# A change to a kernel

A Trainium2 kernel in raw Bass. Each change is traced through the code before it is run; then its result is given, and at the end why.

## The inputs

From the reference program:

~~~python
kernel_name = 'mk_xattn_ffn_d1_seqx_r4_ad2f57'
~~~

The reference program's inputs, by name, type and shape:

~~~text
x: float32 [4, 512, 512]
ctx_2048: float32 [4, 512, 512]
L0_xattn_Wq: float32 [512, 512]
L0_xattn_bq: float32 [512]
L0_xattn_Wkv: float32 [512, 1024]
L0_xattn_bkv: float32 [1024]
L0_xattn_Wp: float32 [512, 512]
L0_xattn_bp: float32 [512]
L0_ffn_router_w: float32 [32, 512]
L0_ffn_expert_bias: float32 [32]
L0_ffn_gate_w: float32 [32, 256, 512]
L0_ffn_up_w: float32 [32, 256, 512]
L0_ffn_down_w: float32 [32, 512, 256]
L0_ffn_shared_gate_w: float32 [256, 512]
L0_ffn_shared_up_w: float32 [256, 512]
L0_ffn_shared_down_w: float32 [512, 256]
~~~

## The kernel

This version passes the check below. Parts that the changes do not touch are left out, as marked.

~~~python
import math
from contextlib import ExitStack
import concourse.bass as bass
from concourse import mybir
F32 = mybir.dt.float32
BF16 = mybir.dt.bfloat16
F16 = mybir.dt.float16
I32 = mybir.dt.int32
U32 = mybir.dt.uint32
I8 = mybir.dt.int8
U8 = mybir.dt.uint8
U16 = mybir.dt.uint16
# ... lines 13 to 15 left out
P = 128
ROUND = 1.5 * 2.0 ** 23
def attention_and_experts(nc, x, ctx_in, wq, wkv, wp, biases, bv, router, ebias, moe_w, out):
    T, D = x.shape
    TK = ctx_in.shape[0]
    DC = D // P
    HD = 32
    H = D // HD
    TT = T // P
    KT = TK // P
    GK = KT // DC
    E = router.shape[1] // DC
    I = D // 2
    TOP = 4
    EW = moe_w.shape[2]
    HALF = TK // 2
    LAG = 7
    BEHIND = 3
    OUT_AT = (9, 10, 11, 13, 14)
    NS = 4
    SURE = T * TOP // P
    RT = SURE + E
    NT = RT + 8
    RING = 8
# ... lines 40 to 47 stand in the diff
    LN255 = math.log(255.0)
    EPS = 1e-5
    PAIR = 2 * H
    xn2_dram = nc.dram_tensor("xn2_dram", (T, D + E), F32, kind="Internal").ap()
    gated_dram = nc.dram_tensor("gated_dram", (T, D), F32, kind="Internal").ap()
    xn_dram = nc.dram_tensor("xn_dram", (T, D), F32, kind="Internal").ap()
    with ExitStack() as es:
        def sb(name, shape, dt):
            return es.enter_context(nc.sbuf_tensor(name, shape, dt))
        psS = [es.enter_context(nc.psum_tensor(f"psS{c}", [P, HALF], F32)) for c in range(2)]
        psAV = [es.enter_context(nc.psum_tensor(f"psAV{c}", [P, D], F32)) for c in range(2)]
        psT = es.enter_context(nc.psum_tensor("psT", [P, D], F32))
        psP = es.enter_context(nc.psum_tensor("psP", [P, D], F32))
        ident = sb("ident", [P, P], F32)
# ... lines 62 to 64 left out
        logits = sb("logits", [P, TT, E], F32)
# ... lines 66 to 78 left out
        def cut(words, dt=F32):
# ... lines 80 to 107 left out
        Z = [cut(H) for _ in range(2)]
# ... lines 109 to 123 left out
        gate_w = [mem[:, at[0] - (2 - c) * D:at[0] - (1 - c) * D] for c in range(2)]
# ... lines 125 to 134 left out
        pb = [cut(TK // 2, BF16).rearrange("p (j b q) -> p j b q", b=2, q=P) for _ in range(NS)]
# ... lines 136 to 141 left out
        p8 = [cut(TK // 4, U8) for _ in range(NS)]
        pT = [cut(TK // 4, U16) for _ in range(NS)]
        xn2T = cut(D).rearrange("p (c t) -> p c t", c=DC)
        qT = [qT0, cut(H * P // 2, BF16).rearrange("p (h q) -> p h q", h=H)]
        gate_w = gate_w + [cut(D), xt]
        assert at[0] <= WORDS - H * P // 2 and 2 * I == D
        at[0] = 0
        MU = 4
        shared_w = cut(EW)
        xg = [cut(D + E) for _ in range(MU)]
        xT = [cut(D).rearrange("p (c t) -> p c t", c=DC) for _ in range(2)]
        gu = [cut(2 * I) for _ in range(2)]
        sg = [cut(I) for _ in range(2)]
        hid = [cut(I) for _ in range(2)]
        hT = [cut(I).rearrange("p (c t) -> p c t", c=I // P) for _ in range(2)]
        y_all = cut(MU * D)
        y = [y_all[:, l * D:(l + 1) * D] for l in range(MU)]
        assert at[0] <= 12 * TK // 2
        absl, ex, u, lnu, inv, score, sel, full, prod, share = (
            cut(TT * E).rearrange("p (t e) -> p t e", t=TT) for _ in range(10))
        onehot = [cut(TT * E).rearrange("p (t e) -> p t e", t=TT) for _ in range(TOP)]
# ... lines 163 to 165 left out
        topf = cut(TT * TOP).rearrange("p (t k) -> p t k", t=TT)
        slotf, slot_n = (cut(TOP * TT).rearrange("p (k t) -> p k t", k=TOP) for _ in range(2))
# ... lines 168 to 200 left out
        bankT = psT[:]
        bankE = (psS[0][:, 0:I], psS[0][:, D:D + I])
        bankH = psP[:, 0:I]
        bankG = (psS[0][:, 0:D], psS[0][:, D:2 * D])
# ... lines 205 to 208 left out
        def sem(name):
            return es.enter_context(nc.semaphore(name))
# ... lines 211 to 214 left out
        av_done = sem("av_done")
# ... lines 216 to 226 left out
        gu_mm = sem("gu_mm")
        gu_ready = sem("gu_ready")
        hT_ready = sem("hT_ready")
        h_ready = sem("h_ready")
# ... lines 231 to 241 left out
        logits_cp = sem("logits_cp")
        passed = sem("passed")
        probs_ready = sem("probs_ready")
# ... lines 245 to 253 left out
        r_abs = sem("r_abs")
        r_bias = sem("r_bias")
        r_chain = sem("r_chain")
        r_exp = sem("r_exp")
        r_iota = sem("r_iota")
        r_ln = sem("r_ln")
        r_mask = sem("r_mask")
        r_plus = sem("r_plus")
        r_soft = sem("r_soft")
        r_sqrt = sem("r_sqrt")
        router_ev = sem("router_ev")
        router_mm = sem("router_mm")
# ... lines 266 to 268 left out
        tokens_tr = sem("tokens_tr")
# ... lines 270 to 285 left out
        x1_ready = sem("x1_ready")
        x1_stored = sem("x1_stored")
        xT_ready = sem("xT_ready")
# ... lines 289 to 310 left out
        shared_in = sem("shared_in")
# ... lines 312 to 322 left out
        own_in = [sem(f"own_in_{i}") for i in range(MU)]
        probs_moved = [sem(f"probs_moved_{i}") for i in range(NS)]
        queries_moved = [sem(f"queries_moved_{i}") for i in range(2)]
        minus_ready = sem("minus_ready")
        scores_made = [sem(f"scores_made_{i}") for i in range(2)]
        tokens_in = [sem(f"tokens_in_{i}") for i in range(4)]
# ... lines 329 to 334 stand in the diff
        def due(value):
            return not isinstance(value, int) or value > 0
# ... lines 337 to 343 left out
        def within(n):
            return not isinstance(n, int) or 0 <= n < TT * H
# ... lines 346 to 352 left out
        def pe_query(pe, t, stage):
            if not there(t):
                return
            if stage == 0:
                pe.wait_ge(xn_in, 16 * (t + 1))
                if due(t - 3):
                    pe.wait_ge(router_ev, t - 3)
# ... lines 360 to 366 left out
            else:
                c = stage - 1
                if c == 0:
# ... lines 370 to 372 left out
                    if due(t - 3):
                        pe.wait_ge(logits_cp, t - 3)
# ... lines 375 to 398 left out
        def pe_route(pe, t, stage):
# ... lines 400 to 407 left out
            else:
                pe.wait_ge(router_ev, t + 1)
# ... lines 410 to 413 left out
                last.then_inc(router_mm, 1)
        def pe_step(pe, tt, l):
# ... lines 416 to 429 left out
            if not isinstance(n, int) or 0 <= n - LAG < TT * H:
                ho, slot, bank = (h - LAG) % H, (l - LAG) % NS, psAV[p if h >= LAG else 1 - p]
# ... lines 432 to 438 stand in the diff
                    pe.wait_ge(early_out, t - 2)
                for b in range(KT):
                    last = nc.tensor.matmul(bank[:, ho * HD:(ho + 1) * HD], pb[slot][:, b // 2, b % 2, :],
                                            v[:, b, ho * HD:(ho + 1) * HD], start=(b == 0), stop=(b == KT - 1))
                last.then_inc(av_done, 1)
            if within(n - 1):
# ... lines 445 to 447 left out
                scores(1, n - 1, p if h else 1 - p, (h - 1) % H)
# ... lines 449 to 460 left out
            if h < DC and gated(t):
                if h == 0:
                    if isinstance(t, int) and t == 3:
                        pe.wait_ge(gate_w_in, 16 * DC)
                    pe.wait_ge(x1_ready, t - 1)
                    pe.wait_ge(router_ev, t - 2)
                last = nc.tensor.matmul(psAV[p][:], xn2T[:, h, :], gate_w[h], start=(h == 0), stop=(h == DC - 1))
                if h == DC - 1:
                    last.then_inc(early_mm, 1)
        def act_step(act, tt, l):
            n, p, h = PAIR * tt + l, l // H, l % H
            t = 2 * tt + p
            if h == 11 and there(t - 2):
                if due(t - 1):
# ... lines 475 to 480 stand in the diff
                act.wait_ge(q8_ready, t + 2)
                nc.scalar.activation(qst[:, :, 0:3, :], hv(q8).unsqueeze(2).to_broadcast([P, H, 3, HD]),
# ... lines 483 to 490 left out
            if h == 15 and there(t - 2):
                if due(t - 1):
                    act.wait_ge(router_mm, t - 1)
                nc.scalar.activation(logits[:, t - 2, :] if isinstance(t, int)
                                         else logits[:, bass.ds(t - 2, 1), :].rearrange("p a e -> p (a e)"),
                                         psP[:, 0:E], ACT.Copy).then_inc(logits_cp, 1)
            if h == 0 and there(t + 1):
                act.wait_ge(query_tr, t + 2)
                nc.scalar.activation(xnT.rearrange("p c t -> p (c t)"), psT[:], ACT.Copy).then_inc(query_ev, 1)
            if h == 4 and gated(t):
# ... lines 501 to 503 left out
                nc.scalar.activation(x1, psAV[p][:], ACT.Copy).then_inc(early_out, 1)
            if h == 7 and there(t - 1):
# ... lines 506 to 509 left out
                nc.scalar.activation(anT.rearrange("p c t -> p (c t)"), psT[:], ACT.Copy).then_inc(attn_ev, 1)
            if h == 13 and there(t - 1):
# ... lines 512 to 516 left out
                    act.wait_ge(xn2_ready, t - 1)
# ... lines 518 to 523 stand in the diff
                if due(16 * use):
                    act.wait_ge(probs_moved[slot], 16 * use)
                nc.scalar.activation(p8[slot], S[slot], ACT.Exp, bias=NB[:, slot:slot + 1],
                                         scale=sq[p][:, h:h + 1], accum_out=Z[p][:, h:h + 1]).then_inc(exp_done, 1)
# ... lines 528 to 553 left out
        def dve_step(dve, tt, l):
            n, p, h = PAIR * tt + l, l // H, l % H
            t = 2 * tt + p
            slot, before = l % NS, (l - 1) % NS
            if there(t):
                dve.wait_ge(scores_made[0], n + 1)
                if due(n - NS + 1):
                    dve.wait_ge(exp_done, n - NS + 1)
                if isinstance(n, int) and n < DC:
                    dve.wait_ge(v8_ready, n + 1)
                nc.vector.tensor_scalar(S[slot][:, 0:HALF], psS[0][:], 1.0, None, ALU.mult, ALU.max,
                                            accum_out=M[:, 2 * slot:2 * slot + 1]).then_inc(half_max[0], 1)
            if h == LAG and there(t - 1):
                if due(H * t):
                    dve.wait_ge(av_done, H * t)
# ... lines 569 to 573 left out
                nc.vector.tensor_tensor(hv(an), hv(psAV[1 - p][:]), bc(rz, HD), ALU.mult).then_inc(attn_done, 1)
# ... lines 575 to 584 left out
        def pool_root(pool, k, t):
            if k == 0:
                pool.wait_ge(ln_ag, t + 1)
                apart(pool, t + 1)
                nc.gpsimd.tensor_scalar(ve[k], mv[:, 1:2], EPS, 1.0, ALU.add, ALU.mult).then_inc(ln_root[k], 1)
            else:
                pool.wait_ge(x1_squared, t + 1)
                apart(pool, t + 1)
                nc.gpsimd.tensor_scalar(ve[k], x1_squares, 1.0 / D, EPS, ALU.mult, ALU.add).then_inc(ln_root[k], 1)
# ... lines 594 to 602 left out
        def pool_normal(pool, t, b):
            pool.wait_ge(ln_root[0], 3 * t + 3)
            apart(pool, t + 1)
            nc.gpsimd.tensor_scalar(x_buf[b], x_buf[b], rstd[0], shift[0], ALU.mult, ALU.add).then_inc(xn_ready, 1)
# ... lines 607 to 613 left out
        def pool_spread(pool, t):
            pool.wait_ge(q8_ready, t + 1)
            apart(pool, t + 1)
            nc.gpsimd.tensor_scalar(qst[:, :, 0:3, :], hv(q8).unsqueeze(2).to_broadcast([P, H, 3, HD]),
                                        1.0, 0.0, ALU.mult, ALU.add).then_inc(q_spread, 1)
        def pool_step(pool, tt, l):
            n, p, h = PAIR * tt + l, l // H, l % H
            t = 2 * tt + p
            if there(t):
                slot = l % NS
# ... lines 624 to 628 left out
                if due(n - NS + 1):
                    pool.wait_ge(exp_done, n - NS + 1)
                    apart(pool, n - NS + 1)
                nc.gpsimd.tensor_scalar(NB[:, slot:slot + 1], M[:, 2 * slot + 1:2 * slot + 2],
                                            nsq[p][:, h:h + 1], LN255, ALU.mult, ALU.add).then_inc(bias_ready, 1)
                if isinstance(n, int) and n < DC // 2:
# ... lines 635 to 641 stand in the diff
                pool.wait_ge(probs_moved[slot], 16 * (use + 1))
                apart(pool, 16 * (use + 1))
                if due(m - NS + 1):
                    pool.wait_ge(av_done, m - NS + 1)
                    apart(pool, m - NS + 1)
                if isinstance(m, int) and m == 0:
                    pool.wait_ge(v_moved, 16 * DC)
                nc.gpsimd.tensor_scalar(
                    pb[slot], pT[slot].bitcast(U8).rearrange("p (j q b) -> p j b q", b=2, q=P),
                    1.0, 0.0, ALU.mult, ALU.add).then_inc(probs_ready, 1)
            if h == 15 and there(t - 1):
                if due(t):
                    pool.wait_ge(x1_ready, t)
# ... lines 655 to 658 left out
            if h == 3 and there(t - 2):
# ... lines 660 to 669 left out
                nc.gpsimd.tensor_scalar(xn2, x1, rstd[1], shift[1], ALU.mult, ALU.add).then_inc(xn2_ready, 1)
            if h == 7 and there(t + 1):
                pool_scale(pool, t + 1, 1 - p)
        def rows(ap, t):
            return ap[t * P:(t + 1) * P, :] if isinstance(t, int) else ap[bass.ds(t * P, P), :]
        def sp_ahead(sp, h):
            if h in SHARED_AT:
                piece = SHARED_AT.index(h)
# ... lines 678 to 681 left out
                sp.dma_start(shared_w[:, words], moe_w[E, :, words]).then_inc(shared_in, 16)
            if h == 9:
                for c in range(2):
                    sp.wait_ge(scores_made[c], (TT - 1) * H + 6)
                sp.wait_ge(early_stored, 16 * MU)
                for k in range(MU):
                    sp.dma_start(xg[k][:, 0:D], rows(gated_dram, k)).then_inc(own_in[k], 16)
        def sp_step(sp, tt, l):
            n, p, h = PAIR * tt + l, l // H, l % H
            t = 2 * tt + p
            if h == 3 and there(t + 2):
                sp.wait_ge(query_tr, t + 2)
                apart(sp, t + 2)
                sp.dma_start(xn, rows(xn_dram, t + 2)).then_inc(xn_in, 16)
            if h == 2 and there(t - 1):
# ... lines 697 to 699 left out
                sp.dma_start(xr, rows(x, t - 1)).then_inc(x_again, 16)
            if isinstance(n, int) and n == H + 2:
                for c in range(DC):
                    sp.dma_start(gate_w[c], moe_w[E, :, c * 2 * I:(c + 1) * 2 * I]).then_inc(gate_w_in, 16)
            if h == 6 and gated(t):
                sp.wait_ge(early_out, t - 2)
                apart(sp, t)
                sp.dma_start(rows(gated_dram, t - 3), x1).then_inc(early_stored, 16)
            if h == 5 and there(t - 2):
# ... lines 709 to 711 left out
                sp.dma_start(rows(xn2_dram, t - 2)[:, 0:D], xn2).then_inc(xn2_stored, 16)
            if h == 10 and there(t + 1):
                sp.wait_ge(q_spread, t + 2)
                apart(sp, t + 2)
                if due(H * t):
                    sp.wait_ge(scores_made[1], H * t)
                    apart(sp, H * t)
                sp.dma_start_transpose(qT[1 - p], qst.rearrange("p h j d -> p (h j d)")).then_inc(queries_moved[1 - p], 16)
            if there(t):
                slot, use = l % NS, (PAIR // NS) * tt + l // NS
                sp.wait_ge(exp_done, n + 1)
                apart(sp, n + 1)
                if due(n - NS + 1):
                    sp.wait_ge(probs_ready, n - NS + 1)
                    apart(sp, n - NS + 1)
                sp.dma_start_transpose(pT[slot].rearrange("p (j q) -> p j q", q=P),
                                           p8[slot].bitcast(U16)).then_inc(probs_moved[slot], 16)
                if isinstance(t, int) and t == TT - 1:
                    sp_ahead(sp, h)
            if h == 15 and there(t - 1):
                if due(t):
                    sp.wait_ge(x1_ready, t)
                    apart(sp, t)
                sp.dma_start(rows(out, t - 1), x1).then_inc(x1_stored, 16)
# ... lines 736 to 749 left out
        def pool_constants(pool):
# ... lines 751 to 758 left out
            nc.gpsimd.tensor_copy(count[:], count_i[:]).then_inc(r_iota, 1)
# ... lines 760 to 787 stand in the diff
            if due(k - 1):
                pe.wait_ge(y_ready, k - 1)
            for c in range(I // P):
                last = nc.tensor.matmul(bankY[o], hT[o][:, c, :], w(DC * 2 * I + c * D, D),
# ... lines 792 to 799 stand in the diff
            act.wait_ge(h_tr, k + 1)
            if due(k - 1):
                act.wait_ge(down_mm, k - 1)
            nc.scalar.activation(hT[o].rearrange("p c t -> p (c t)"), bank_of(k, o), ACT.Copy).then_inc(hT_ready, 1)
        def gate_of(k, o):
            return xg[k % MU] if isinstance(k, int) and k < GATED else gu[o]
        def act_silu(act, k, o):
            if isinstance(k, int) and k < GATED:
                act.wait_ge(early_clamped, k + 1)
            else:
                act.wait_ge(gu_ready, k - GATED + 1)
            if due(k - 1):
                act.wait_ge(h_ready, k - 1)
            nc.scalar.activation(sg[o], gate_of(k, o)[:, 0:I], ACT.Silu).then_inc(silu_ready, 1)
        def dve_gate(dve, k, o):
# ... lines 815 to 821 stand in the diff
                dve.wait_ge(h_tr, k - 1)
            nc.vector.tensor_tensor(hid[o], sg[o], gate_of(k, o)[:, I:2 * I], ALU.mult).then_inc(h_ready, 1)
        def shared_weights(at0, n):
            return shared_w[:, at0:at0 + n]
# ... lines 826 to 864 stand in the diff
            pe.wait_ge(r_mask, 2)
# ... lines 866 to 873 left out
        def pe_ends(pe):
            pe.wait_ge(r_ends, 1)
            nc.tensor.transpose(bankX[0:E, E:E + P], ends, ident[:]).then_inc(r_totals, 1)
# ... lines 877 to 880 left out
        def pe_list(pe, j):
            pe.wait_ge(list_made, 3 * j + 3)
            for t in range(TT):
                last = nc.tensor.matmul(bankL, place_hot[j % 2][:, t, :], named[j % 2][:, t, :],
                                        start=(j == 0 and t == 0), stop=(j == TOP - 1 and t == TT - 1))
            last.then_inc(listed, 1)
        def act_early_out(act, k):
            act.wait_ge(down_mm, k + 1)
            if k >= MU:
                act.wait_ge(y_stored[k % MU], 16 * (k // MU))
            nc.scalar.activation(y[k % MU], bankY[k % 2], ACT.Copy).then_inc(y_ready, 1)
        def act_early(act):
            def first(array):
                return array[:, 0:TA, :]
            def rest(array):
                return array[:, TA:TT, :]
# ... lines 897 to 922 stand in the diff
            nc.scalar.activation(rest(ex), rest(absl), ACT.Exp, scale=-1.0).then_inc(r_exp, 1)
            act.wait_ge(r_plus, 2)
# ... lines 925 to 943 stand in the diff
            def then(instruction):
# ... lines 945 to 949 left out
            def gate(k):
                dve_gate(dve, k, k % 2)
            def hidden(k):
                dve_hid(dve, k, k % 2)
            grid_of = count[:, 0:E].unsqueeze(1)
            def soft_first(c, turn):
                dve.wait_ge(r_exp, turn)
                v_.tensor_scalar(u[:, c, :], ex[:, c, :], 1.0, None, ALU.add).then_inc(r_plus, 1)
                dve.wait_ge(r_plus, turn)
                then(v_.tensor_scalar(full[:, c, :], u[:, c, :], -1.0, None, ALU.add))
                then(v_.tensor_tensor(prod[:, c, :], ex[:, c, :], full[:, c, :], ALU.subtract))
                then(v_.reciprocal(inv[:, c, :], u[:, c, :]))
                then(v_.tensor_tensor(prod[:, c, :], prod[:, c, :], inv[:, c, :], ALU.mult))
                then(v_.tensor_scalar(sel[:, c, :], logits[:, c, :], 0.0, None, ALU.max))
            def soft_last(c, turn):
                dve.wait_ge(r_ln, turn)
                then(v_.tensor_tensor(prod[:, c, :], prod[:, c, :], lnu[:, c, :], ALU.add))
                v_.tensor_tensor(full[:, c, :], sel[:, c, :], prod[:, c, :], ALU.add).then_inc(r_soft, 1)
            def choose_first(c, tiles, turn):
                dve.wait_ge(r_sqrt, turn)
                dve.wait_ge(r_bias, 16)
                then(v_.tensor_tensor(sel[:, c, :], score[:, c, :],
                                      ebias_sb[:].unsqueeze(1).to_broadcast([P, len(tiles), E]), ALU.add))
                for t in tiles:
                    last = v_.max(top8[:, t, :], sel[:, t, :])
                then(last)
            def choose_last(c, tiles, between):
                for t in tiles:
                    last = v_.max_index(top8i[:, t, :], top8[:, t, :], sel[:, t, :])
                then(last)
                then(v_.tensor_copy(topf[:, c, :], top8i[:, c, 0:TOP]))
                grid = grid_of.to_broadcast([P, len(tiles), E])
                for j in range(TOP):
                    then(v_.tensor_tensor(onehot[j][:, c, :], grid, topf[:, c, j:j + 1].to_broadcast([P, len(tiles), E]),
                                          ALU.is_equal))
                    if j >= 1:
                        then(v_.tensor_tensor(full[:, c, :], onehot[0][:, c, :] if j == 1 else full[:, c, :],
                                              onehot[j][:, c, :], ALU.add))
# ... lines 988 to 1025 stand in the diff
            then(v_.memset(ones_e, 1.0))
            dve.wait_ge(r_totals, 1)
            then(v_.tensor_scalar(tiles_of, bankX[:, 0:E], 1.0 / P, (P - 1.0) / P - 0.5 + 0.5 / P, ALU.mult, ALU.add))
            then(v_.tensor_scalar(tiles_of, tiles_of, ROUND, ROUND, ALU.add, ALU.subtract))
            v_.tensor_tensor_scan(ends, ones_e, tiles_of, 0.0, ALU.mult, ALU.add).then_inc(r_ends, 1)
# ... lines 1031 to 1049 stand in the diff
            places = count_h[:].unsqueeze(1).to_broadcast([P, TT, P])
            def name_of(j, half):
                if j >= 2:
                    dve.wait_ge(listed, j - 1)
                for t in range(half * TT // 2, (half + 1) * TT // 2):
                    last = v_.tensor_scalar(named[j % 2][:, t, :], count[:, 0:NT], slot_n[:, j, t:t + 1],
                                            token_id[:, t:t + 1], ALU.is_equal, ALU.mult)
                last.then_inc(list_made, 1)
# ... lines 1058 to 1060 left out
                v_.tensor_tensor(place_hot[j % 2], places, slot_i[:, j, :].unsqueeze(2).to_broadcast([P, TT, P]),
                                 ALU.is_equal).then_inc(list_made, 1)
# ... lines 1063 to 1075 stand in the diff
                    then(v_.tensor_copy(ends_col[0:E, :], bankX[0:E, E:E + 1]))
                    v_.tensor_scalar(passed_hot[0:E, :], count[0:E, 0:NT], ends_col[0:E, :], None, ALU.is_ge).then_inc(r_ends, 1)
            dve.wait_ge(listed, TOP)
            then(v_.tensor_scalar(pad_of, bankL, 0.0, 2.0 * T, ALU.is_equal, ALU.mult))
            v_.scalar_tensor_tensor(rows_sb, bankL, -1.0, pad_of, ALU.add, ALU.add).then_inc(rows_ready, 1)
            then(v_.tensor_scalar(extraf, ends[:, E - 1:E], 0.5, -SURE / 2.0 + 0.25, ALU.mult, ALU.add))
            then(v_.tensor_scalar(extraf, extraf, ROUND, ROUND, ALU.add, ALU.subtract))
# ... lines 1083 to 1090 left out
        def load_expert(sp, e, s, piece):
            words = slice(piece * EW // 2, (piece + 1) * EW // 2)
            sp.dma_start(ring[:, s * EW + words.start:s * EW + words.stop], moe_w[e, :, words]).then_inc(expert_in[s], 16)
# ... lines 1094 to 1116 stand in the diff
                sp.wait_ge(expert_in[s], 32)
                sp.sem_inc(expert_there, 1)
            sp.wait_ge(listed, TOP)
            for s in range(FREE_RING, RING):
                for piece in range(2):
                    load_expert(sp, s, s, piece)
        def sp_experts(sp):
            for s in range(FREE_RING, RING):
# ... lines 1125 to 1168 left out
        def pool_gather(pool, l, list_column):
            nc.gpsimd.indirect_dma_start(out=xg[l], out_offset=None, in_=xn2_dram,
                                         in_offset=bass.IndirectOffsetOnAxis(list_column, 0),
                                         bounds_check=T - 1, oob_is_err=False).then_inc(tokens_in[l], 16)
        def pool_add(pool, out_rows, values, landed):
            nc.gpsimd.indirect_dma_start(out=out, out_offset=bass.IndirectOffsetOnAxis(out_rows, 0),
                                         in_=values, in_offset=None, compute_op=ALU.add,
                                         bounds_check=T - 1, oob_is_err=False).then_inc(landed, 16)
        def pool_gather_next(pool, kk, l):
            k = MU * kk + l
            pool.wait_ge(share_kept, k - SHARED + 1)
# ... lines 1180 to 1186 stand in the diff
                apart(pool, k)
                pool_gather(pool, l, next_rows[l])
# ... lines 1189 to 1220 left out
        def pool_early(pool):
            def add(k):
                pool.wait_ge(y_ready, k + 1)
                pool.wait_ge(x1_stored, 16 * (k + 1))
                pool_add(pool, own_rows[:, k:k + 1], y[k % MU], y_stored[k % MU])
            def clamp(k):
                pool.wait_ge(own_in[k % MU], 16 * (k // MU + 1))
                nc.gpsimd.tensor_scalar(xg[k % MU][:, 0:D], xg[k % MU][:, 0:D], 7.0, -7.0,
# ... lines 1229 to 1253 stand in the diff
                pool.wait_ge(y_stored[o], 16 * SHARED // MU)
            routed(pool, pool_step_routed, pool_tail)
        def expert_of(eng, k):
            return eng.value_load(column(te_sb[0:1, :], k - SHARED), min_val=0, max_val=E - 1)
        def weights_of(e):
# ... lines 1259 to 1270 stand in the diff
                if c == DC // 2 and between[0]:
                    pe_hidden(pe, k - 1, 1 - o)
                last = nc.tensor.matmul(bankG[o], stationary[:, c, :], w(c * 2 * I, 2 * I), start=(c == 0), stop=(c == DC - 1))
            last.then_inc(gu_mm, 1)
# ... lines 1275 to 1294 left out
        def act_place(act, kk, l, pieces):
            k, i = MU * kk + l, l % 2
            whole = xT_routed[l].rearrange("p c (t b) -> p c t b", t=4)
            for piece in pieces:
                if piece == 0:
# ... lines 1300 to 1302 left out
                    else:
                        act.wait_ge(gu_mm, k - MU + 1 - GATED)
                    nc.scalar.activation(xT_routed[l].rearrange("p c t -> p (c t)"),
                                         blocks[i].rearrange("p c t b -> p (c t b)"), ACT.Copy).then_inc(placed, 1)
                else:
# ... lines 1308 to 1312 left out
                    nc.scalar.activation(whole[to, :, 1 - j::2, :], blocks[i][of, :, j::2, :],
                                         ACT.Copy).then_inc(xT_ready if last else placed, 1)
# ... lines 1315 to 1343 left out
        def dve_turn(dve, kk, l, h):
            k, i = MU * kk + l, l % 2
            if h == 0:
                dve.wait_ge(tokens_in[l], 16 * (kk - FIRST + 1))
# ... lines 1348 to 1354 stand in the diff
                    blocks[i][64 * g:64 * g + 64, :, 2 * h:2 * h + 2, :].rearrange("p c t b -> p c (t b)"),
                    xg[l][rows_in, 0:D].rearrange("p (c g d) -> p c g d", c=DC, g=2)[:, :, g, :])
            if h == 1:
                last.then_inc(turned, 1)
        def dve_keep(dve, kk, l):
# ... lines 1360 to 1364 left out
            nc.vector.tensor_copy(kept[l], xg[l][:, bass.ds(e + D, 1)]).then_inc(share_kept, 1)
# ... lines 1366 to 1396 left out
        def _(sp):
            sp.dma_start(bias_sb, biases).then_inc(bias_in, 16)
            sp.dma_start(ct[0], rows(ctx_in, 0)).then_inc(context_in[0], 16)
            wkv_chunks = wkv.rearrange("(c p) n -> p c n", p=P)
            for r in range(1, 4):
                sp.dma_start(ct[r], rows(ctx_in, r)).then_inc(context_in[r], 16)
            sp.dma_start(wkv_sb[:, :, D:2 * D], wkv_chunks[:, :, D:2 * D]).then_inc(w_kv, 16)
            sp.dma_start(bvT, bv).then_inc(w_kv, 16)
            sp.dma_start(x_buf[0], rows(x, 0)).then_inc(x_in, 16)
# ... lines 1406 to 1426 left out
            def store_normal(t, b):
# ... lines 1428 to 1432 left out
                sp.dma_start(rows(xn_dram, t), x_buf[b]).then_inc(xn_stored, 16)
            def normals(g, last=False):
                for r in range(4):
# ... lines 1436 to 1440 left out
                    if not (last and r == 3):
                        sp.dma_start(x_buf[(r + 1) % 4], rows(x, i + 1)).then_inc(x_in, 16)
# ... lines 1443 to 1456 left out
            sp.dma_start(xn, rows(xn_dram, 0)).then_inc(xn_in, 16)
# ... lines 1458 to 1467 left out
            sp.dma_start(xn, rows(xn_dram, 1)).then_inc(xn_in, 16)
# ... lines 1469 to 1483 left out
        def _(pool):
            nc.gpsimd.memset(ident[:], 0.0).then_inc(constants_ready, 1)
# ... lines 1486 to 1494 left out
            nc.gpsimd.tensor_copy(identb[:], ident[:]).then_inc(constants_ready, 1)
# ... lines 1496 to 1508 left out
            for m in range(DC):
# ... lines 1510 to 1512 left out
                nc.gpsimd.tensor_scalar(by_parity(vTb[:, m, :]), keyed(vT8[:, m, :]),
                                            1.0, 0.0, ALU.mult, ALU.add).then_inc(v_whole, 1)
# ... lines 1515 to 1573 left out
        def _(dve):
            def rest(g, r):
# ... lines 1576 to 1583 left out
            def keys(g):
                last = isinstance(g, int) and g == GK - 1
                first = isinstance(g, int) and g == 0
# ... lines 1587 to 1716 left out
    D = x.shape[-1]
# ... lines 1718 to 1744 left out
~~~

## The check

Each version is built for the chip and then run in the instruction-level simulator with its race detector on. The run must end, and the outputs must be finite and agree with the reference within bounds. A version can fail by a data race, a semaphore race, a deadlock, NaN or inf, wrong values, a read of memory that it has not written, or a refusal by the build. The simulator fills memory that was never written with NaN and refuses most reads of bytes that still belong to an earlier tile.

## Change 1, to the kernel above

~~~diff
--- before.py
+++ after.py
@@ -40,8 +40,8 @@
     FREE_RING = 5
     SHARED = TT
     GATED = TT - 3
-    EARLY = 6
-    TA = TT - 2
+    TA = TT - 3
+    LAST = TT * H - 1
     SHARED_PIECES = 4
     SHARED_AT = (5, 6, 7, 8)
     QSCALE = 1.0 / math.sqrt(HD)
@@ -329,6 +329,7 @@
         y_stored = [sem(f"y_stored_{i}") for i in range(MU)]
         gate_w_in = sem("gate_w_in")
         early_mm = sem("early_mm")
+        probs_wide = sem("probs_wide")
         early_out = sem("early_out")
         early_clamped = sem("early_clamped")
         early_stored = sem("early_stored")
@@ -432,7 +433,12 @@
                 if isinstance(n, int) and n == LAG:
                     pe.wait_ge(v_moved, 16 * DC)
                     pe.wait_ge(wp_scaled, DC)
-                pe.wait_ge(probs_ready, n - LAG + 1)
+                if isinstance(n, int) and n - LAG == LAST - 1:
+                    pe.wait_ge(probs_wide, 1)
+                elif isinstance(n, int) and n - LAG == LAST:
+                    pe.wait_ge(probs_ready, LAST)
+                else:
+                    pe.wait_ge(probs_ready, n - LAG + 1)
                 if ho == 0 and due(t - 1):
                     pe.wait_ge(x1_ready, t - 1)
                 if ho == 0 and gated(t):
@@ -475,6 +481,8 @@
                     act.wait_ge(router_tr, t - 1)
                 if gated(t):
                     act.wait_ge(early_mm, t - 2)
+                if isinstance(t, int) and t >= TT:
+                    act.wait_ge(gu_mm, t - TT + 1)
                 nc.scalar.activation(xn2T.rearrange("p c t -> p (c t)"), psT[:], ACT.Copy).then_inc(router_ev, 1)
             if h == 10 and there(t + 1):
                 act.wait_ge(queries_moved[p], 16 * (tt + 1))
@@ -518,6 +526,11 @@
                 if gated(t):
                     act.wait_ge(early_stored, 16 * (t - 2))
                 nc.scalar.activation(x1, psAV[1 - p][:], ACT.Copy, accum_out=x1_sum).then_inc(x1_ready, 1)
+            if isinstance(n, int) and n == LAST - 1:
+                act.wait_ge(logits_cp, TA)
+                nc.scalar.activation(absl[:, 0:TA, :], logits[:, 0:TA, :], ACT.Abs).then_inc(r_abs, 1)
+                act.wait_ge(r_abs, 1)
+                nc.scalar.activation(ex[:, 0:TA, :], absl[:, 0:TA, :], ACT.Exp, scale=-1.0).then_inc(r_exp, 1)
             if there(t):
                 slot, use = l % NS, (PAIR // NS) * tt + l // NS
                 act.wait_ge(bias_ready, n + 1)
@@ -635,7 +648,7 @@
                     for c in (2 * n, 2 * n + 1):
                         nc.gpsimd.tensor_scalar(wp_sb[:, c, :], wp_sb[:, c, :], sv[:, c:c + 1], 1.0, ALU.mult,
                                                     ALU.mult).then_inc(wp_scaled, 1)
-            if not isinstance(n, int) or 0 <= n - BEHIND < TT * H:
+            if not isinstance(n, int) or 0 <= n - BEHIND < TT * H and n - BEHIND != LAST - 1:
                 m = n - BEHIND
                 slot = (l - BEHIND) % NS
                 use = (PAIR // NS) * tt + (l - BEHIND) // NS
@@ -760,28 +773,28 @@
             nc.gpsimd.tensor_copy(part[:], part_i[:]).then_inc(r_iota, 1)
             pool.wait_ge(r_iota, 7)
             nc.gpsimd.tensor_copy(count_h[:], count[:]).then_inc(r_iota, 1)
-        def pe_tokens(pe, k, l):
-            pe.wait_ge(own_in[l], 16 * (k // MU + 1))
-            if due(k - GATED):
-                pe.wait_ge(xT_ready, k - GATED)
-            for c in range(DC):
-                last = nc.tensor.transpose(bankT[:, c * P:(c + 1) * P], xg[l][:, c * P:(c + 1) * P], ident[:])
-            last.then_inc(tokens_tr, 1)
         def bank_of(k, o):
-            return bankE[o] if isinstance(k, int) and k < GATED else bankH
+            return bankE[o] if isinstance(k, int) and k < SHARED else bankH
         def pe_hidden(pe, k, o):
             pe.wait_ge(h_ready, k + 1)
-            if due(k):
+            if isinstance(k, int) and k < SHARED:
+                if due(k - 1):
+                    pe.wait_ge(hT_ready, k - 1)
+            else:
                 pe.wait_ge(hT_ready, k)
             for c in range(I // P):
                 last = nc.tensor.transpose(bank_of(k, o)[:, c * P:(c + 1) * P], hid[o][:, c * P:(c + 1) * P], ident[:])
             last.then_inc(h_tr, 1)
-        def pe_up(pe, k, o, w):
-            pe.wait_ge(xT_ready, k - GATED + 1)
-            if due(k - GATED - 1):
-                pe.wait_ge(gu_ready, k - GATED - 1)
+        def bank_up(k):
+            return psT[:] if k == SHARED - 1 else psAV[0][:]
+        def pe_up(pe, k):
+            pe.wait_ge(router_ev, k + 1)
+            if k == GATED:
+                pe.wait_ge(x1_ready, TT - 1)
+            elif k == GATED + 1:
+                pe.wait_ge(gu_ready, 1)
             for c in range(DC):
-                last = nc.tensor.matmul(bankG[o], xT[o][:, c, :], w(c * 2 * I, 2 * I), start=(c == 0), stop=(c == DC - 1))
+                last = nc.tensor.matmul(bank_up(k), xn2T[:, c, :], gate_w[c], start=(c == 0), stop=(c == DC - 1))
             last.then_inc(gu_mm, 1)
         def pe_down(pe, k, o, w):
             pe.wait_ge(hT_ready, k + 1)
@@ -792,8 +805,8 @@
                                         start=(c == 0), stop=(c == I // P - 1))
             last.then_inc(down_mm, 1)
         def act_tokens(act, k, o):
-            act.wait_ge(tokens_tr, k - GATED + 1)
-            if due(k - GATED - 1):
+            act.wait_ge(tokens_tr, k - SHARED + 1)
+            if due(k - SHARED - 1):
                 act.wait_ge(gu_mm, k - GATED - 1)
             nc.scalar.activation(xT[o].rearrange("p c t -> p (c t)"), bankT, ACT.Copy).then_inc(xT_ready, 1)
         def act_hidden(act, k, o):
@@ -815,7 +828,8 @@
             dve.wait_ge(gu_mm, k - GATED + 1)
             if due(k - 1):
                 dve.wait_ge(silu_ready, k - 1)
-            nc.vector.tensor_scalar(gu[o], bankG[o], 7.0, -7.0, ALU.min, ALU.max).then_inc(gu_ready, 1)
+            bank = bank_up(k) if isinstance(k, int) and k < SHARED else bankG[o]
+            nc.vector.tensor_scalar(gu[o], bank, 7.0, -7.0, ALU.min, ALU.max).then_inc(gu_ready, 1)
         def dve_hid(dve, k, o):
             dve.wait_ge(silu_ready, k + 1)
             if due(k - 1):
@@ -826,39 +840,36 @@
         def pe_early(pe):
             for l in range(PAIR):
                 pe_step(pe, TT // 2, l)
-                if l == 1:
-                    pe.wait_ge(shared_in, 16 * SHARED_PIECES)
+                if l == 0:
+                    pe_up(pe, GATED)
+                if l == LAG:
                     for c in range(2):
                         pe.wait_ge(half_max[c], TT * H)
-                if 2 <= l < 2 + 2 * EARLY:
-                    k = l // 2 - 1
-                    if l % 2 == 0:
-                        pe_hidden(pe, k, k % 2)
-                    else:
-                        pe_down(pe, k, k % 2, shared_weights)
-            pe.wait_ge(router_ev, TT)
-            pe.wait_ge(logits_cp, TT)
-            for k in range(EARLY, GATED):
+                    pe_hidden(pe, 0, 0)
+                if l == 14:
+                    pe_up(pe, GATED + 1)
+                if l == 28:
+                    pe_hidden(pe, 1, 1)
+            pe_up(pe, GATED + 2)
+            pe.wait_ge(shared_in, 16 * SHARED_PIECES)
+            pe_down(pe, 0, 0, shared_weights)
+            for k in range(2, SHARED):
                 pe_hidden(pe, k, k % 2)
-                if k > EARLY:
-                    pe_down(pe, k - 1, (k - 1) % 2, shared_weights)
-                if k == GATED - 4:
+                pe_down(pe, k - 1, (k - 1) % 2, shared_weights)
+                if k == 2:
+                    pe.wait_ge(logits_cp, TT)
+                    pe.wait_ge(x1_ready, TT)
+                    pe.wait_ge(gu_ready, 2)
                     pe_ranks(pe)
-            for k in range(GATED, SHARED):
-                o, before_o = k % 2, (k - 1) % 2
-                pe_tokens(pe, k, k % MU)
-                if k > GATED:
-                    pe_hidden(pe, k - 1, before_o)
-                pe_down(pe, k - 1, before_o, shared_weights)
-                if k == GATED:
-                    pe.wait_ge(hT_ready, GATED)
+                if k == 5:
                     pe_ends(pe)
-                pe_up(pe, k, o, shared_weights)
-            pe_list(pe, 0)
-            pe_hidden(pe, SHARED - 1, (SHARED - 1) % 2)
+                if k == 12:
+                    pe_list(pe, 0)
+                if k == 15:
+                    pe_list(pe, 1)
             pe_down(pe, SHARED - 1, (SHARED - 1) % 2, shared_weights)
             pe_experts(pe)
-            for j in range(1, TOP):
+            for j in range(2, TOP):
                 pe_list(pe, j)
         def pe_ranks(pe):
             pe.wait_ge(r_iota, 2)
@@ -897,26 +908,20 @@
             for l in range(PAIR):
                 act_step(act, TT // 2, l)
                 if l == 0:
-                    act.wait_ge(logits_cp, TA)
-                    nc.scalar.activation(first(absl), first(logits), ACT.Abs).then_inc(r_abs, 1)
-                    act.wait_ge(r_abs, 1)
-                    nc.scalar.activation(first(ex), first(absl), ACT.Exp, scale=-1.0).then_inc(r_exp, 1)
+                    act.wait_ge(r_plus, 1)
+                    nc.scalar.activation(first(lnu), first(u), ACT.Ln).then_inc(r_ln, 1)
+                if l == 1:
                     for k in range(2):
                         act_silu(act, k, k)
-                if 2 <= l < 2 + 2 * EARLY:
-                    k = l // 2 - 1
-                    if l % 2 == 0:
-                        act_hidden(act, k, k % 2)
-                        if k + 2 < EARLY + 1:
-                            act_silu(act, k + 2, k % 2)
-                    else:
-                        act_early_out(act, k)
-                if l == 3:
-                    act.wait_ge(r_plus, 1)
-                    nc.scalar.activation(first(lnu), first(u), ACT.Ln).then_inc(r_ln, 1)
-                if l == 7:
                     act.wait_ge(r_soft, 1)
                     nc.scalar.activation(first(score), first(full), ACT.Sqrt).then_inc(r_sqrt, 1)
+                if l == 4:
+                    act_hidden(act, 0, 0)
+                if l == 7:
+                    for k in range(2, 4):
+                        act_silu(act, k, k % 2)
+                if l == 27:
+                    act_hidden(act, 1, 1)
             act.wait_ge(logits_cp, TT)
             nc.scalar.activation(rest(absl), rest(logits), ACT.Abs).then_inc(r_abs, 1)
             act.wait_ge(r_abs, 2)
@@ -925,19 +930,12 @@
             nc.scalar.activation(rest(lnu), rest(u), ACT.Ln).then_inc(r_ln, 1)
             act.wait_ge(r_soft, 2)
             nc.scalar.activation(rest(score), rest(full), ACT.Sqrt).then_inc(r_sqrt, 1)
-            for k in range(EARLY, GATED):
+            act_early_out(act, 0)
+            for k in range(2, SHARED):
+                if k + 2 < SHARED:
+                    act_silu(act, k + 2, k % 2)
                 act_hidden(act, k, k % 2)
-                if k + 1 < GATED:
-                    act_silu(act, k + 1, (k + 1) % 2)
-                if k > EARLY:
-                    act_early_out(act, k - 1)
-            for k in range(GATED, SHARED):
-                act_tokens(act, k, k % 2)
-                if k > GATED:
-                    act_hidden(act, k - 1, (k - 1) % 2)
                 act_early_out(act, k - 1)
-                act_silu(act, k, k % 2)
-            act_hidden(act, SHARED - 1, (SHARED - 1) % 2)
             act_early_out(act, SHARED - 1)
         def dve_early(dve):
             done = [0]
@@ -988,38 +986,43 @@
                     if j in between:
                         hidden(between[j])
                 v_.tensor_copy(maskb.rearrange("p (t e) -> p t e", t=TT)[:, c, :], full[:, c, :]).then_inc(r_mask, 1)
-            most, last_two = slice(0, TA), slice(TA, TT)
+            def clamp(k):
+                dve.wait_ge(own_in[k], 16)
+                v_.tensor_scalar(xg[k][:, 0:D], xg[k][:, 0:D], 7.0, -7.0, ALU.min, ALU.max).then_inc(early_clamped, 1)
+            def widen(m):
+                slot = m % NS
+                dve.wait_ge(probs_moved[slot], 16 * (m // NS + 1))
+                dve.wait_ge(av_done, m - NS + 1)
+                v_.tensor_scalar(pb[slot], pT[slot].bitcast(U8).rearrange("p (j q b) -> p j b q", b=2, q=P),
+                                 1.0, 0.0, ALU.mult, ALU.add).then_inc(probs_wide, 1)
+            most, rest = slice(0, TA), slice(TA, TT)
             for l in range(PAIR):
                 dve_step(dve, TT // 2, l)
                 if l == 0:
-                    dve.wait_ge(logits_cp, TA)
                     dve.wait_ge(r_iota, 8)
+                    for k in range(MU):
+                        clamp(k)
+                    soft_first(most, 1)
+                    widen(LAST - 1)
+                    gate(GATED)
+                    soft_last(most, 1)
                     hidden(0)
                     hidden(1)
-                    soft_first(most, 1)
-                    hidden(2)
-                if l == 3:
-                    soft_last(most, 1)
-                    hidden(3)
-                if l == 7:
+                if l == LAG:
                     choose_first(most, range(0, TA), 1)
-                    hidden(4)
-                    choose_last(most, range(0, TA), {1: 5})
+                    choose_last(most, range(0, TA), {1: 2, 2: 3})
                     then(v_.tensor_scalar(token_id, count[:, 0:TT], float(P), part[:, 0:1], ALU.mult, ALU.add))
-            dve.wait_ge(av_done, TT * H)
-            dve.wait_ge(router_mm, TT)
-            dve.wait_ge(logits_cp, TT)
-            hidden(6)
-            soft_first(last_two, 2)
-            soft_last(last_two, 2)
-            choose_first(last_two, range(TA, TT), 2)
-            choose_last(last_two, range(TA, TT), {})
+                    gate(GATED + 1)
+            soft_first(rest, 2)
+            soft_last(rest, 2)
+            gate(GATED + 2)
+            choose_first(rest, range(TA, TT), 2)
+            choose_last(rest, range(TA, TT), {})
             dve.wait_ge(r_mask, 2)
-            hidden(7)
+            hidden(4)
             then(v_.tensor_tensor(prod, score, full, ALU.mult))
-            hidden(8)
             then(v_.tensor_reduce(share_sum, prod, AX.X, ALU.add))
-            hidden(9)
+            hidden(5)
             then(v_.tensor_scalar(share_sum, share_sum, 1e-20, None, ALU.add))
             then(v_.reciprocal(share_sum, share_sum))
             v_.tensor_tensor(share, prod, share_sum.unsqueeze(2).to_broadcast([P, TT, E]), ALU.mult).then_inc(share_ready, 1)
@@ -1031,19 +1034,20 @@
             dve.wait_ge(r_ends, 1)
             then(v_.tensor_tensor(base, ends, tiles_of, ALU.subtract))
             then(v_.tensor_scalar(base, base, float(P), None, ALU.mult))
-            hidden(10)
+            hidden(6)
             then(v_.tensor_tensor(sel, bankR.rearrange("p (t e) -> p t e", t=TT),
                                   base.unsqueeze(1).to_broadcast([P, TT, E]), ALU.add))
             then(v_.tensor_tensor(prod, onehot[0], sel, ALU.mult))
-            hidden(11)
             then(v_.tensor_reduce(slotf[:, 0, :], prod, AX.X, ALU.add))
+            hidden(7)
             then(v_.tensor_tensor(prod, onehot[1], sel, ALU.mult))
             then(v_.tensor_reduce(slotf[:, 1, :], prod, AX.X, ALU.add))
             then(v_.tensor_tensor(prod, onehot[2], sel, ALU.mult))
-            hidden(12)
+            hidden(8)
             then(v_.tensor_reduce(slotf[:, 2, :], prod, AX.X, ALU.add))
             then(v_.tensor_tensor(prod, onehot[3], sel, ALU.mult))
             then(v_.tensor_reduce(slotf[:, 3, :], prod, AX.X, ALU.add))
+            hidden(9)
             then(v_.tensor_scalar(slot_n, slotf, 1.0 / P, -0.5 + 0.5 / P, ALU.mult, ALU.add))
             then(v_.tensor_scalar(slot_n, slot_n, ROUND, ROUND, ALU.add, ALU.subtract))
             then(v_.scalar_tensor_tensor(slot_i, slot_n, -float(P), slotf, ALU.mult, ALU.add))
@@ -1063,13 +1067,12 @@
             dve.wait_ge(xn2_stored, 16 * TT)
             dve.wait_ge(x1_stored, 16 * TT)
             for j in range(TOP):
-                if j < SHARED - GATED:
-                    gate(GATED + j)
-                    name_of(j, 0)
-                    hidden(GATED + j)
-                else:
-                    name_of(j, 0)
+                name_of(j, 0)
+                if j < 3:
+                    hidden(10 + 2 * j)
                 name_of(j, 1)
+                if j < 3:
+                    hidden(11 + 2 * j)
                 place_of(j)
                 if j == 0:
                     dve.wait_ge(r_totals, 2)
@@ -1094,23 +1097,27 @@
         def sp_early(sp):
             def tokens(k):
                 sp.wait_ge(h_ready, k - MU + 1)
-                source = rows(gated_dram, k) if k < GATED else rows(xn2_dram, k)[:, 0:D]
-                sp.dma_start(xg[k % MU][:, 0:D], source).then_inc(own_in[k % MU], 16)
+                sp.dma_start(xg[k % MU][:, 0:D], rows(gated_dram, k)).then_inc(own_in[k % MU], 16)
             sp.wait_ge(early_stored, 16 * GATED)
             for l in range(PAIR):
                 sp_step(sp, TT // 2, l)
-                if l in (5, 6, 8, 9):
-                    tokens((5, 6, 8, 9).index(l) + MU)
+                if l == 5:
+                    tokens(4)
+                    tokens(5)
+                if l == 21:
+                    tokens(6)
+                    tokens(7)
             sp.wait_ge(x1_stored, 16 * TT)
             sp.wait_ge(xn2_stored, 16 * TT)
             sp.wait_ge(av_done, TT * H)
             sp.wait_ge(router_mm, TT)
             sp.wait_ge(logits_cp, TT)
-            for k in range(2 * MU, SHARED):
+            sp.wait_ge(gu_mm, SHARED - GATED)
+            assert GATED == 2 * MU + FREE_RING
+            for k in range(2 * MU, GATED):
                 tokens(k)
-                if k < 2 * MU + FREE_RING:
-                    for piece in range(2):
-                        load_expert(sp, k - 2 * MU, k - 2 * MU, piece)
+                for piece in range(2):
+                    load_expert(sp, k - 2 * MU, k - 2 * MU, piece)
             sp.wait_ge(share_ready, 1)
             sp.dma_start(xn2_dram[:, D:D + E].rearrange("(t p) e -> p t e", p=P), share).then_inc(share_stored, 16)
             for s in range(FREE_RING):
@@ -1180,7 +1187,7 @@
             apart(pool, k)
             if isinstance(kk, int):
                 if k - SHARED < BY_PE:
-                    pool.wait_ge(tokens_tr, k + 1 - GATED)
+                    pool.wait_ge(tokens_tr, k + 1 - SHARED)
                 pool_gather(pool, l, rows_sb[:, k - SHARED + MU:k - SHARED + MU + 1])
             else:
                 pool.wait_ge(next_rows_ready, k - SHARED - 2 * MU + 2)
@@ -1229,25 +1236,18 @@
                                         ALU.min, ALU.max).then_inc(early_clamped, 1)
             for l in range(PAIR):
                 pool_step(pool, TT // 2, l)
-                if l < MU:
-                    clamp(l)
-                if l in (5, 7, 9):
-                    clamp(MU + (l - 5) // 2)
-                if l in (6, 8):
-                    add((l - 6) // 2)
-            for k in range(2, SHARED):
-                if k + 5 < GATED:
-                    clamp(k + 5)
+            for k in range(MU, MU + 2):
+                clamp(k)
+            for k in range(SHARED):
+                if k + MU + 2 < GATED:
+                    clamp(k + MU + 2)
                 add(k)
             pool_first(pool)
         def pool_first(pool):
             pool.wait_ge(rows_ready, 1)
             pool.wait_ge(share_stored, 16)
+            pool.wait_ge(h_ready, GATED)
             for l in range(MU):
-                if l < GATED - SHARED + MU:
-                    pool.wait_ge(h_ready, SHARED - MU + l + 1)
-                else:
-                    pool.wait_ge(tokens_tr, SHARED - MU + l + 1 - GATED)
                 pool_gather(pool, l, rows_sb[:, l:l + 1])
         def pool_routed(pool):
             for o in range(MU):
@@ -1259,12 +1259,15 @@
             return lambda at0, n: ring[:, bass.ds((e % RING) * EW + at0, n)]
         def pe_gathered(pe, kk, l):
             pe.wait_ge(tokens_in[l], 16 * (kk - FIRST + 1))
-            pe.wait_ge(xT_ready, MU * kk + l - GATED)
+            if MU * kk + l > SHARED:
+                pe.wait_ge(xT_ready, MU * kk + l - SHARED)
+            else:
+                pe.wait_ge(gu_ready, SHARED - GATED)
             for c in range(DC):
                 last = nc.tensor.transpose(bankT[:, c * P:(c + 1) * P], xg[l][:, c * P:(c + 1) * P], ident[:])
             last.then_inc(tokens_tr, 1)
         def pe_up_around(pe, k, w, stationary, between):
-            pe.wait_ge(xT_ready, k + 1 - GATED)
+            pe.wait_ge(xT_ready, k + 1 - SHARED)
             pe.wait_ge(gu_ready, k - 1 - GATED)
             o = between[1]
             for c in range(DC):
@@ -1348,7 +1351,7 @@
                 if isinstance(kk, int) and k - SHARED < BY_PE + 2:
                     dve.wait_ge(down_mm, SHARED)
                 else:
-                    dve.wait_ge(xT_ready, k - 1 - GATED)
+                    dve.wait_ge(xT_ready, k - 1 - SHARED)
             rows_in = slice(64 * h, 64 * h + 64)
             for g in range(2):
                 last = nc.vector.transpose(
~~~

### Trace

1. The hunks in the diff's order.
- Constants: EARLY goes, TA becomes TT - 3, LAST = TT*H - 1.
- New semaphore `probs_wide`.
- `pe_step`: heads LAST-1 and LAST wait on other semaphores before reading `pb`.
- `act_step`, h == 11: `gu_mm` wait before `xn2T` is overwritten, for t >= TT.
- `act_step`, n == LAST-1: Abs and Exp of `logits` into `absl` and `ex`, moved up.
- `pool_step`: head LAST-1 is no longer widened.
- `pe_tokens` removed. `bank_of` gives `bankE` for k < SHARED. `pe_hidden` has a weaker `hT_ready` wait. `pe_up` now reads `xn2T` and `gate_w` and writes `psAV[0]` or `psT`.
- `act_tokens` counts from SHARED. `dve_gate` reads `bank_up(k)`.
- `pe_early`, `act_early`, `dve_early`, `sp_early` and `pool_early` are reordered. DVE gains `clamp` and `widen`, and gates of tiles 13, 14 and 15 move forward.
- Gather, `pe_gathered`, `pe_up_around` and `dve_turn` have their `tokens_tr` and `xT_ready` counts rebased.

2. Sizes. `assert GATED == 2 * MU + FREE_RING` gives GATED = 8 + 5 = 13, so TT = SHARED = 16. The `h == 15` steps and the `v_moved` code fit H = 16, PAIR = 32. Then LAST = 255, LAG = 7, and TA = 13. The closing pair has tt = 8 and n = 256 + l, with t = 16 for l < 16 and 17 after it.

3. Do the split heads keep their counts? Head 254 is used by PE at n = 261 (l = 5), with `pe.wait_ge(probs_wide, 1)`. Head 255 at l = 6 waits `probs_ready` 255. Pool widens 0..253 and 255, which is 255 increments, so the last is head 255. Heads up to 253 wait n - LAG + 1 <= 254, all met in order. SP's largest wait is `probs_ready, n - NS + 1` = 252 at n = 255. The counts hold.

4. Can DVE's `widen(254)` pass at l == 0? Slot 2, `probs_moved[2]` to 16*64, which SP issues at n = 254. Then `dve.wait_ge(av_done, 251)`: head 250 is multiplied at n = 257, PE's l = 1. Before that PE stands in `pe_up(pe, GATED)`, after l == 0, waiting `router_ev` 14 and `x1_ready` 15. Tile 13's `router_ev` comes at t = 15, h = 11, and `x1_ready` 15 at t = 15, h = 13. Both lie in ACT's earlier steps. PE proceeds, and `widen` completes.

5. Is `psAV[0]` free for `pe_up(13)`? Heads 249..255 at p = 0, h < LAG go to `psAV[1 - p]` = `psAV[1]`. The last reader of `psAV[0]` for tile 14 is `activation(x1, psAV[1 - p][:]...)` at t = 15, which increments `x1_ready` to 15, the value waited for. `xn2T` holds tile 13 until ACT's l = 11, where `act.wait_ge(gu_mm, 1)` guards the overwrite. Closed by those two waits.

6. Semaphore order of `early_clamped`: DVE increments it for k = 0..3 and Pool from k = 4. Could Pool's be counted first? Pool's clamp(4) waits `own_in[0]` at 32, filled by `tokens(4)`, which waits `h_ready` 1. That needs hidden(0), placed in DVE after its four clamps. So the order is fixed.

7. DVE at l == 0, line by line:
- `dve.wait_ge(r_iota, 8)`: Pool constants, independent.
- clamp(0..3): `own_in` at 16 each, issued by `sp_ahead` at h == 9 of t = 15.
- `soft_first(most, 1)`: waits `r_exp` 1, given by ACT at n = 254, before its exponent for 254. Then `r_plus` 1.
- `widen(254)`: passes, step 4.
- `gate(GATED)`: `dve_gate(dve, 13, 1)`.
- `soft_last(most, 1)`, `hidden(0)`, `hidden(1)` come only after that.

8. What does `gate(13)` wait for? The printed context reads `dve.wait_ge(gu_mm, k - GATED + 1)`, met at 1 by `pe_up(13)`. Then `if due(k - 1): dve.wait_ge(silu_ready, k - 1)`. With k = 13 that is `silu_ready >= 12`. The diff leaves this line unchanged. In the earlier version gate(13) stood in the j loop, with twelve and more silus reachable before it. Now the gate is the first item of the drain.

9. Who gives 12? `silu_ready` is incremented in `act_silu`, once per k. ACT's order: at l == 0 `act.wait_ge(r_plus, 1)` and the Ln, both reachable. At l == 1 `act_silu(0)` and `act_silu(1)`: they wait `early_clamped` 1 and 2, given in step 7, and `due(k - 1)` is false for both. So `silu_ready` reaches 2. The next line is `act.wait_ge(r_soft, 1)`. `r_soft` comes from `soft_last(most, 1)`, which DVE runs after `gate(13)`. ACT stops there with `silu_ready` = 2.

10. Could anything else supply the missing ten? Even without the `r_soft` wait, `act_silu(2)` waits `h_ready` 1, and `h_ready` is incremented in `dve_hid`, again behind `gate(13)` on DVE. `act_silu` of routed tiles is later still on ACT. Some lines are left out, but the printed increments of `silu_ready` are per silu on ACT, and attention has no Silu. The cycle is DVE gate(13) -> `silu_ready` 12 -> ACT -> `r_soft` 1 -> DVE soft_last.

11. Do the other engines break it? PE goes through l = 1..6, then at l == LAG runs `pe_hidden(0)`, which waits `h_ready` 1 and halts. SP's `tokens(4)` waits `h_ready` 1 and halts. Pool halts for want of `own_in`, `y_ready` or an attention result. All wait on DVE, so the hang does not depend on timing.

12. Remaining places, briefly.
- `gate(14)` waits `silu_ready` 13 before silus 4 and up can run, the same fault again.
- `gate(15)` waits 14 likewise.
- `absl` and `ex` are written at n = 254 in memory cut afresh over attention buffers. Which buffer lies there is in left-out lines, so a race cannot be shown or excluded.
- `pe_hidden`'s `hT_ready, k - 1` matches two alternating `bankE` banks.
- The rebased `xT_ready` counts agree with three fewer `act_tokens` calls.

13. Weighing. The certain fault is the stale `silu_ready, k - 1` wait in `dve_gate`, met by DVE in the first step of the closing pair, with ACT held by `r_soft`. The early `absl`/`ex` write would come sooner if it clashed, but nothing printed shows that. The forecast is a deadlock.

Verdict before the run: it deadlocks (chance of passing: 3 in 100).

### Result

The version deadlocked.

~~~text
DeadlockException: Deadlock detected!
simulate(): machine quiescent with 21 timeline(s) still parked — deadlock:
  core 0 I-11195: parked on SemWait { wait: SyncWait { sync_type: semaphore, id: 119, ant_name: Some("h_ready"), wait_mode: sem_ge_imm, wait_value: Some(1), wait_reg: None }, receive_overhead_ns: 29 }
  core 0 I-2884: parked on SemWait { wait: SyncWait { sync_type: semaphore, id: 175, ant_name: Some("x1_ready"), wait_mode: sem_ge_imm, wait_value: Some(16), wait_reg: None }, receive_overhead_ns: 35 }
  core 0 I-4483: parked on SemWait { wait: SyncWait { sync_type: semaphore, id: 151, ant_name: Some("r_soft"), wait_mode: sem_ge_imm, wait_value: Some(1), wait_reg: None }, receive_overhead_ns: 8 }
[cut]
~~~

## Trying a fix

Steps 8 and 9 found it: the parked waits `r_soft` 1 and `h_ready` 1 need DVE, stuck in `gate(13)` at `silu_ready` 12. Gates 13 and 14 overwrite no earlier gate; gate 15 would overwrite tile 13's `gu[1]`, so it needs another buffer: the still idle `xT[1]`.

~~~diff
--- before.py
+++ after.py
@@ -816,4 +816,6 @@
             nc.scalar.activation(hT[o].rearrange("p c t -> p (c t)"), bank_of(k, o), ACT.Copy).then_inc(hT_ready, 1)
         def gate_of(k, o):
+            if isinstance(k, int) and k == SHARED - 1:
+                return xT[o].rearrange("p c t -> p (c t)")
             return xg[k % MU] if isinstance(k, int) and k < GATED else gu[o]
         def act_silu(act, k, o):
@@ -827,8 +829,8 @@
         def dve_gate(dve, k, o):
             dve.wait_ge(gu_mm, k - GATED + 1)
-            if due(k - 1):
+            if not isinstance(k, int) or k >= SHARED:
                 dve.wait_ge(silu_ready, k - 1)
             bank = bank_up(k) if isinstance(k, int) and k < SHARED else bankG[o]
-            nc.vector.tensor_scalar(gu[o], bank, 7.0, -7.0, ALU.min, ALU.max).then_inc(gu_ready, 1)
+            nc.vector.tensor_scalar(gate_of(k, o), bank, 7.0, -7.0, ALU.min, ALU.max).then_inc(gu_ready, 1)
         def dve_hid(dve, k, o):
             dve.wait_ge(silu_ready, k + 1)
~~~

The three early gates now wait only for their product and use three separate buffers; routed gates keep their `silu_ready` wait. `xT[1]` is next written for a routed tile, after PE has seen `h_ready` 16. The printed counts then let every engine finish. The risks are left-out lines: an alias of `xT`, a bank shared with `psT`, or a race on `absl` and `ex` that the deadlock hid. Chance of passing: 66 in 100.

The patched version passed the check.

The run confirms that the version ends with the patched gates and agrees with the reference; it was not run on a chip. The patch cures the fault: the impossible waits go, and the reuse that the last of them guarded goes with them. It gives up nothing of the change, only the idle half of `xT` until tile 15 is through. A separate buffer is one way; a later gate 15 was not tried. Neither hunk was tested alone.

## Why change 1 failed

The deciding rule comes from the code: a wait must not need increments that sit behind it in a cycle. Before the change the order of the calls protected these lines: `gate(13)` came after `hidden(12)`, which already requires `silu_ready` 13.

A chip would hang too; the debugging page of the Trainium skill names unsatisfiable semaphore waits as a cause of hangs.

The trace in hindsight. The forecast of a deadlock was right, and steps 8 and 9 decided it.

Step 1 is loose in saying that heads LAST-1 and LAST wait on other semaphores: only LAST-1 moves to `probs_wide`, while LAST still waits on `probs_ready`, with the count LAST, as step 3 has it.

Step 8 is false in "Now the gate is the first item of the drain": four clamps, `soft_first` and `widen(LAST - 1)` come before it, as step 7 itself lists.

Step 12's further waits are the same fault, and the patched version drops both. They are not alike in what they guarded, though: 13 for gate 14 protected nothing, while 14 for gate 15 covered `act_silu` of tile 13, which reads `gu[1]`. Dropping that one alone would have exposed the buffer. `hidden(13)`, which reads the other half of `gu[1]`, now also comes after `gate(15)` on DVE, so that wait alone would not have kept the buffer safe.

Step 12's doubt about `absl` and `ex` rested on left-out lines; those writes stay in the patched version, and the simulator reported no race there. Step 11's halting places for PE, SP and Pool rest partly on left-out lines; the printed message names no engine, and the wait for `silu_ready` 12 is not among its printed lines.

To carry over. When a call is moved earlier on one engine, recompute every wait inside its helper with the real index, and check that the engine supplying that count can reach it without anything that now stands behind the call. If such a wait is dropped, find which buffer reuse it guarded.
